# A change to a kernel

A Trainium2 kernel in Tile. Each change is traced through the code before it is run; then its result is given, and at the end why.

## The inputs

The reference program's inputs, by name, type and shape:

~~~text
x: float32 [64, 256, 256]
adj: int32 [64, 256, 256]
L0_gnn_W1: float32 [256, 256]
L0_gnn_a1: float32 [512, 1]
L0_gnn_W2: float32 [256, 256]
L0_gnn_a2: float32 [512, 1]
L0_gnn_w_ff1: float32 [256, 1024]
L0_gnn_b_ff1: float32 [1024]
L0_gnn_w_ff2: float32 [1024, 256]
L0_gnn_b_ff2: float32 [256]
L0_gnn_g_ln1: float32 [256]
L0_gnn_b_ln1: float32 [256]
L0_gnn_g_ln2: float32 [256]
L0_gnn_b_ln2: float32 [256]
L1_gnn_Wq: float32 [256, 256]
L1_gnn_bq: float32 [256]
L1_gnn_Wk: float32 [256, 256]
L1_gnn_bk: float32 [256]
L1_gnn_Wv: float32 [4, 256, 256]
L1_gnn_bv: float32 [4, 256]
L1_gnn_Wo: float32 [256, 256]
L1_gnn_bo: float32 [256]
L1_gnn_W1: float32 [256, 1024]
L1_gnn_b1: float32 [1024]
L1_gnn_W2: float32 [1024, 256]
L1_gnn_b2: float32 [256]
L1_gnn_g1: float32 [256]
L1_gnn_beta1: float32 [256]
L1_gnn_g2: float32 [256]
L1_gnn_beta2: float32 [256]
~~~

## The kernel

This version passes the check below. Parts that the changes do not touch are left out, as marked.

~~~python
import math
from contextlib import ExitStack
from itertools import chain
import concourse.bass as bass
import concourse.tile as tile
from concourse import mybir
from concourse.masks import make_identity
from concourse._compat import with_exitstack
F32 = mybir.dt.float32
I32 = mybir.dt.int32
U8 = mybir.dt.uint8
U32 = mybir.dt.uint32
AF = mybir.ActivationFunctionType
ALU = mybir.AluOpType
AX = mybir.AxisListType
P = 128
NEG = -9000000000000000.0
ALPHA = 0.2
EPS = 1e-5
SAFE = 1e25
STEEP = 30.0
SHIFT = 40.0
EVEN = 1e-37
HURRIED = 2
START = {"tensor": 12.0, "vector": 11.0, "scalar": 12.0, "gpsimd": 0.0, "sync": 40.0}
@with_exitstack
def two_layers(ctx: ExitStack, tc: tile.TileContext, t: dict, out: bass.AP, flag: bass.AP):
    nc = tc.nc
    B, N, D = out.shape
    NPAIR = B // 2
    KC = D // P
    FF = t["L0_gnn_w_ff1"].shape[1]
    NF = FF // P
    R = t["L1_gnn_Wv"].shape[0]
    H = 8
    DH = D // H
    HQ = P // DH
    SCALE = 1.0 / math.sqrt(DH)
    assert N == 256 and D == 256 and R == 4
    const = ctx.enter_context(tc.tile_pool(name="const", bufs=1))
    io = ctx.enter_context(tc.tile_pool(name="io", bufs=1))
    ident = const.tile([P, P], F32, name="ident")
    make_identity(nc, ident)
    shift = const.tile([P, 1], F32, name="shift")
    nc.vector.memset(shift, -SHIFT)
    mhalf = const.tile([P, 4], F32, name="mhalf")
    nc.vector.memset(mhalf, -0.5)
    ones = const.tile([P, DH], F32, name="ones")
    nc.vector.memset(ones, 1.0)
    reach = const.tile([P, NPAIR, 2 * KC], F32, name="reach")
    most = const.tile([P, NPAIR, 4], F32, name="most")
    steep = const.tile([P, NPAIR, 2], F32, name="steep")
    rises = [const.tile([P, 2, 32], F32, name=f"rise{n}") for n in range(2)]
    for rise in rises:
        nc.vector.memset(rise, 0.0)
    def weights(name, pool=const):
        w = t[name]
        kc, m = w.shape[0] // P, w.shape[1]
        s = pool.tile([P, kc, m], F32, name="w_" + name)
        nc.sync.dma_start(s, w.rearrange("(c p) m -> p c m", p=P))
        return s
    def on_all(name, n, pool=const):
        v = t[name]
        s = pool.tile([P, n], F32, name="b_" + name)
        nc.sync.dma_start(s, bass.AP(tensor=v.tensor, offset=v.offset, ap=[[0, P], [1, n]]))
        return s
    def column(name):
        s = const.tile([P, t[name].shape[1]], F32, name="c_" + name)
        nc.sync.dma_start(s, t[name])
        return s
    w12 = const.tile([P, KC, D + 4], F32, name="w12")
    with tc.tile_pool(name="setup", bufs=1) as setup, \
            tc.tile_pool(name="psetup", bufs=2, space=bass.MemoryType.PSUM) as psetup:
        w1T, a2 = weights("L0_gnn_W1T", setup), on_all("L0_gnn_a2", 2 * D, setup)
        right = setup.tile([P, KC, D + 4], F32, name="right")
        nc.sync.dma_start(right[:, :, :D], t["L0_gnn_W2"].rearrange("(c p) m -> p c m", p=P))
        nc.sync.dma_start(right[:, :, D + 2:], t["L0_gnn_a1c"])
        junk = setup.tile([P, D], F32, name="junk")
        for s in range(2):
# ... lines 80 to 83 left out
        for m in range(KC):
            pw = psetup.tile([P, 512], F32, name="pw")
# ... lines 86 to 89 left out
    work = ctx.enter_context(tc.tile_pool(name="work", bufs=1))
    small = ctx.enter_context(tc.tile_pool(name="small", bufs=4))
    scratch = ctx.enter_context(tc.tile_pool(name="scratch", bufs=4, space=bass.MemoryType.DRAM))
    psum = ctx.enter_context(tc.tile_pool(name="psum", bufs=8, space=bass.MemoryType.PSUM))
    def bank():
        return psum.tile([P, 512], F32, name="ps")
    engines = {"tensor": mybir.EngineType.PE, "vector": mybir.EngineType.DVE, "scalar": mybir.EngineType.Activation,
               "gpsimd": mybir.EngineType.Pool, "sync": mybir.EngineType.SP}
    clock = dict(START)
    waiting = {engine: [] for engine in engines if engine != "tensor"}
    alone = {}
    free = {name: [0.0] * n for name, n in (("bank", 8), ("a", 2 * HQ), ("m", 2 * HQ), ("h", 2 * HQ), ("yb", 2), ("yT", 3), ("yTa", 1),
                                             ("xT", 1), ("rows", 1), ("e", 2), ("adjT", 3), ("x", 4))}
    table = [None]
    class Event:
        def __init__(self):
            self.time, self.then = None, []
    def happens(event, time):
        event.time = time
        for piece in event.then:
            piece["missing"] -= 1
            piece["ready"] = max(piece["ready"], time)
            if not piece["missing"]:
                waiting[piece["engine"]].append(piece)
    def put(engine, us, emit, *events, rank=1, lag=0.15, function=None, needs=None, frees=(), event=None):
        piece = {"engine": engine, "us": us, "emit": emit, "rank": rank, "lag": lag, "function": function,
                 "needs": needs, "frees": frees, "event": event or Event(), "ready": 0.0, "missing": 0}
        for e in events:
            if e.time is None:
                piece["missing"] += 1
                e.then.append(piece)
            else:
                piece["ready"] = max(piece["ready"], e.time)
        if not piece["missing"]:
            waiting[engine].append(piece)
        return piece["event"]
    def frees_at(time, names):
        for name in names:
            free[name].append(time)
    def begins(engine, ready, needs, count=1):
        if needs:
            if len(free[needs]) < count:
                return None
            ready = max(ready, sorted(free[needs])[count - 1])
        return max(ready, clock[engine])
    def takes(needs, count=1):
        for _ in range(count if needs else 0):
            free[needs].remove(min(free[needs]))
    def at_time(us):
        event = Event()
        event.time = us
        return event
    def took(us):
        clock["tensor"] += us
        return at_time(clock["tensor"] + 0.15)
    last, seen = {}, [0]
    def keep_order():
        traced = nc.cur_bb.bb.instructions
        for ins in traced[seen[0]:]:
            if ins.engine in engines.values():
                if ins.engine in last:
                    tc.add_manual_dep(ins, last[ins.engine].name, mybir.DependencyInfo(
                        mybir.DependencyClass.NoSync, mybir.DependencyReason.DATA), reason="plan")
                last[ins.engine] = ins
        seen[0] = len(traced)
    def run(besides, ways, together):
        going, ways = [[besides, *next(besides)]], iter(ways)
        together += 1
        while True:
            while len(going) < together and (way := next(ways, None)) is not None:
                going.append([way, *next(way)])
            first = []
            for engine, pieces in waiting.items():
                times = [(at, n) for n, p in enumerate(pieces) if (at := begins(engine, p["ready"], p["needs"])) is not None]
                if times:
                    first.append((min(times)[0], engine, times))
            times = []
            for n, (way, events, name, banks, *more) in enumerate(going):
                if alone.get(name) in (None, way) and all(e.time is not None for e in events):
                    at = begins("tensor", max([e.time for e in events], default=0.0), "bank" if banks else None, banks)
                    for needs in more:
                        at = None if at is None else begins("tensor", at, needs)
                    if at is not None:
                        times.append((at, n))
            if times:
                first.append((min(times)[0], "tensor", times))
            if not first:
                assert not going
                return
            now, engine, times = min(first)
            able = [n for at, n in times if at <= now]
            clock[engine] = now
            if engine == "tensor":
                g = going[min(able, key=lambda n: (going[n][2] == "ff" or alone.get("ff") is going[n][0], n))]
                if g[2]:
                    alone[g[2]] = g[0]
                takes("bank", g[3])
                for needs in g[4:]:
                    takes(needs)
                step = next(g[0], None)
                if step is None:
                    together -= g[0] is besides
                    going.remove(g)
                else:
                    g[1:] = step
            else:
                piece = waiting[engine].pop(min(able, key=lambda n: (waiting[engine][n]["rank"], waiting[engine][n]["ready"])))
                takes(piece["needs"])
                if piece["function"] and piece["function"] != table[0]:
                    table[0] = piece["function"]
                    clock[engine] += 1.3
                piece["emit"]()
                clock[engine] += piece["us"]
                end = clock[engine] + piece["lag"]
                frees_at(end, piece["frees"])
                happens(piece["event"], end)
            keep_order()
    def done_with(name):
        del alone[name]
    def of_graph(b):
        return slice(2 * b, 2 * b + 2)
    def load(pair, at=None):
        to, rows = {}, slice(2 * pair, 2 * pair + 2)
        def xT():
            to["xT"] = io.tile([P, KC, 512], F32, name="xT")
            nc.sync.dma_start(to["xT"], t["xT"][pair].rearrange("(c p) b n -> p c (b n)", p=P))
        def adjT():
            to["adjT"] = io.tile([P, 4, N], I32, name="adjT", bufs=3)
            nc.sync.dma_start(to["adjT"], t["adjT"][rows].rearrange("b (c p) n -> p (b c) n", p=P))
        def x():
            to["x"] = io.tile([P, 4, D], F32, name="x", bufs=4)
            nc.sync.dma_start(to["x"], t["x"][rows].rearrange("b (c p) d -> p (b c) d", p=P))
        if at is None:
            return to, [put("sync", 0.5, emit, rank=3, lag=4.0, needs=emit.__name__) for emit in (xT, adjT, x)]
        for emit in (xT, adjT, x):
            takes(emit.__name__, free[emit.__name__] != [])
            emit()
        return to, [at_time(at)] * 3
    def addends(y, there, at, layer, pair):
        rise = rises[layer]
        ratio, at_home = small.tile([P, 4], F32, name="ratio"), {}
        of_kind = rise.rearrange("p j (n s) -> p n j s", n=4)[:, :, :, 0]
        def largest():
            nc.vector.tensor_reduce(steep[:, pair, layer:layer + 1], y[:, :, at:at + 2], axis=AX.XY, op=ALU.max,
                                    apply_absolute_value=True)
        def exps():
            e1 = y[:, :, at].rearrange("p (b j) -> p b j", b=2)
            nc.scalar.activation(of_kind[:, 0::2], e1, AF.Exp, bias=shift[:, 0:1])
            nc.scalar.activation(of_kind[:, 1::2], e1, AF.Exp, bias=shift[:, 0:1], scale=ALPHA)
            nc.scalar.activation(ratio, y[:, :, at + 1], AF.Exp, scale=ALPHA - 1.0)
        put("vector", 0.15, largest, *there, rank=3)
        there = put("scalar", 0.6, exps, *there, rank=0, function="exp")
        if pair < HURRIED:
            yield [there], None, 4, "rows"
            at_home["rows"] = rows = work.tile([P, 8, 4, 32], F32, name="rows")
            copied = []
            for n in range(4):
# ... lines 247 to 249 left out
                def copy(n=n, p=p):
                    nc.scalar.activation(rows[:, :, n], p[:, :N].rearrange("p (q c) -> p q c", q=8), AF.Copy)
                copied.append(put("scalar", 0.33, copy, took(0.3), rank=0, frees=["bank"]))
            return at_home, ratio, copied
        def turn():
            at_home["blocks"] = small.tile([P, 2, 32], F32, name="blocks", bufs=2)
            nc.vector.transpose(at_home["blocks"].rearrange("p j c -> p (j c)"), rise.rearrange("p j c -> p (j c)"))
        def store():
            at_home["row"] = scratch.tile([2, 16, 32], F32, name="row")
            nc.sync.dma_start(at_home["row"].rearrange("j q c -> q j c"), at_home["blocks"][0:P:8])
        def spread():
            at_home["rows"] = rows = work.tile([P, 8, 4, 32], F32, name="rows")
            nc.sync.dma_start(rows.rearrange("p q n c -> p (q n c)"),
                              at_home["row"].rearrange("j q c -> (j q c)").partition_broadcast(P))
        there = put("vector", 0.2, turn, there, rank=0)
        there = put("sync", 0.4, store, there, rank=0, lag=1.9)
        return at_home, ratio, [put("sync", 0.4, spread, there, rank=0, lag=3.8, needs="rows")]
    def gat_weights(y, at, at_home, ratio, there, to, empty, b):
        of = {}
        def weigh(j):
            k = 2 * b + j
            if j == 0:
                of["e"] = work.tile([P, 2, N], F32, name="e", bufs=2)
                of["sums"], of["rs"] = small.tile([P, 2], F32, name="sums"), small.tile([P, 2], F32, name="rs")
            e, sums, rs, rows = of["e"], of["sums"], of["rs"], at_home["rows"]
            nc.vector.scalar_tensor_tensor(e[:, j].rearrange("p (q c) -> p q c", q=8), rows[:, :, 2 * b + 1],
                                           ratio[:, k:k + 1], rows[:, :, 2 * b], op0=ALU.mult, op1=ALU.max)
            nc.vector.scalar_tensor_tensor(e[:, j], to["adjT"][:, k], empty[:, k:k + 1], e[:, j],
                                           op0=ALU.max, op1=ALU.min, accum_out=sums[:, j:j + 1])
            if j == 1:
                nc.vector.reciprocal(rs, sums)
        def scale():
            for j in range(2):
                k = 2 * b + j
                nc.scalar.activation(y[:, k, :at], y[:, k, :at], AF.Copy, scale=of["rs"][:, j:j + 1])
        there = put("vector", 0.9, lambda: weigh(0), *there, rank=0, needs="e")
        there = put("vector", 1.0, lambda: weigh(1), there, rank=0, frees=["rows"] * b)
        return of, put("scalar", 0.85, scale, there, rank=0)
    def gat_layers(pair, to, loads):
        yield loads[:1], "gat", 2
        empty = small.tile([P, 4], F32, name="empty")
        y = work.tile([P, 4, D + 4], F32, name="xw", bufs=2)
        def largest():
            nc.vector.tensor_reduce(most[:, pair], to["adjT"].bitcast(U32), axis=AX.X, op=ALU.max)
            nc.vector.tensor_scalar(empty, most[:, pair], 0.0, EVEN, ALU.is_le, ALU.mult)
        def evacuated(to, k, wide, ps):
            return put("scalar", 0.33, lambda: nc.scalar.activation(to[:, k, :wide], ps[:, :wide], AF.Copy),
                       took(0.88), frees=["bank"])
        emptied = put("vector", 1.35, largest, loads[1], rank=2)
        there = []
        for b in range(2):
            for j in range(2):
                k, ps = 2 * b + j, bank()
                for c in range(KC):
                    nc.tensor.matmul(ps[:, :D + 4], lhsT=to["xT"][:, c, k * P:(k + 1) * P], rhs=w12[:, c],
                                     start=c == 0, stop=c == KC - 1)
                there.append(evacuated(y, k, D + 4, ps))
            if b == 0:
                yield [], None, 2
        frees_at(clock["tensor"], ["xT"] * (pair > 0))
        at_home, ratio, there = yield from addends(y, there, D + 2, 0, pair)
        e = [gat_weights(y, D + 2, at_home, ratio, [emptied, *there], to, empty, b) for b in range(2)]
        there = []
        for b in range(2):
            yield [e[b][1], *([] if b or not pair else [through_gat[pair - 1]])], None, 2
            if b == 0:
                z = work.tile([P, 4, D + 4], F32, name="xw", bufs=2)
            for i in range(2):
                ps = bank()
                for j in range(2):
                    nc.tensor.matmul(ps[:, :D + 2], lhsT=e[b][0]["e"][:, j, i * P:(i + 1) * P], rhs=y[:, 2 * b + j, :D + 2],
                                     start=j == 0, stop=j == 1)
                there.append(evacuated(z, 2 * b + i, D + 2, ps))
            frees_at(clock["tensor"], ["e"])
        done_with("gat")
        at_home, ratio, there = yield from addends(z, there, D, 1, pair)
        e = [gat_weights(z, D, at_home, ratio, there, to, empty, b) for b in range(2)]
        normal = {}
        for b in range(2):
# ... lines 329 to 334 left out
            there = took(1.73)
            frees_at(there.time, ["e"])
            added = add_rows(to["x"], ps, b, there, loads[2])
            transposed(to["x"], layernorm(to["x"], ln[0], b, added, biased[0]), normal, b, pair, 0)
        happens(through_gat[pair], clock["tensor"])
        return normal
    def add_rows(y, p, b, *events):
        rows = y[:, of_graph(b), :].rearrange("p k d -> p (k d)")
        return put("vector", 0.6, lambda: nc.vector.tensor_tensor(rows, p, rows, ALU.add), *events, frees=["bank"])
    def layernorm(r, gb, b, *events):
        g, beta, _ = gb
        st = mv = rstd = None
        rows = [r[:, 2 * b + j, :] for j in range(2)]
        def statistics():
            nonlocal st, mv, rstd
            st, mv = small.tile([P, 2, 6], F32, name="st"), small.tile([P, 2, 2], F32, name="mv")
            rstd = small.tile([P, 2], F32, name="rstd")
            for j in range(2):
                nc.vector.bn_stats(st[:, j, :], rows[j])
                nc.vector.bn_aggr(mv[:, j, :], st[:, j, :])
            nc.vector.tensor_scalar(rstd, mv[:, :, 1], EPS, None, ALU.add)
        def centre():
            for j in range(2):
                nc.vector.scalar_tensor_tensor(rows[j], rows[j], mv[:, j, 0:1], g, op0=ALU.subtract, op1=ALU.mult)
        def scale():
            for j in range(2):
                nc.vector.scalar_tensor_tensor(rows[j], rows[j], rstd[:, j:j + 1], beta, op0=ALU.mult, op1=ALU.add)
        there = put("vector", 1.15, statistics, *events)
        power = put("gpsimd", 0.8, lambda: nc.gpsimd.tensor_tensor(rstd, rstd, mhalf[:, :2], ALU.pow), there)
        return put("vector", 0.8, scale, power, put("vector", 0.8, centre, there))
    def hurried(pair, stage):
        return (pair, stage) in ((0, 0), (1, 0), (NPAIR - 2, 2), (NPAIR - 1, 1), (NPAIR - 1, 2))
    def transposed(y, ready, to, b, pair, stage):
        if hurried(pair, stage):
            to[b] = ready
            return
        blocks = home = None
        def turn():
            nonlocal blocks
            blocks = work.tile([P, 8, 2, 32], F32, name="yb", bufs=2)
            nc.vector.transpose(blocks, y[:, of_graph(b), :].rearrange("p k (g i) -> p g k i", g=8))
        def store():
            nonlocal home
            home = scratch.tile([P, 512], F32, name="home")
            nc.sync.dma_start(home, blocks.rearrange("p g k i -> p (g k i)"))
        def gather():
            if b == 0:
                to["yT"] = work.tile([P, 2, 4, KC * 64], F32, name="yT", bufs=3)
            for q in range(4):
                nc.sync.dma_start(to["yT"][32 * q:32 * q + 32, b],
                                  home[:, 128 * q:128 * q + 128].rearrange("(a j) n -> j a n", a=4))
        there = put("vector", 0.65, turn, ready, needs="yb")
        there = put("sync", 0.4, store, there, lag=2.1, frees=["yb"])
        to[b] = put("sync", 1.75, gather, there, *([to[0]] if b else []), lag=2.1, needs=None if b else "yT")
    def transposed_on_tensor(y, to):
        for b in range(2):
            if b == 0:
                yield [to[b]], None, 1, "yT"
                to["yT"] = work.tile([P, 2, 4, KC * 64], F32, name="yT", bufs=3)
            else:
                yield [to[b]], None, 1
            p = bank()
            for c in range(KC):
                for j in range(2):
                    for q in range(4):
                        at = q * 64 + c * 32
                        nc.tensor.matmul(p[32 * q:32 * q + 32, c * N + j * P:c * N + (j + 1) * P],
                                         lhsT=y[:, 2 * b + j, at:at + 32], rhs=ident, start=True, stop=True)
            def copy(b=b, p=p):
                nc.scalar.activation(to["yT"][:, b].rearrange("p a (ck i) -> p ck a i", i=32),
                                     p.rearrange("p (ck a i) -> p ck a i", a=4, i=32), AF.Copy)
            to[b] = put("scalar", 0.55, copy, took(0.75), frees=["bank"])
    def feed_forward(y, normal, w, func, relieved, gb, pair, stage):
        w1, b1, w2 = w
        onwards = stage == 0
        if hurried(pair, stage):
            yield from transposed_on_tensor(y, normal)
        f = []
        for m in range(NF):
            if m == 0:
                yield [normal[0], normal[1]], "ff", 1
                yT = [normal["yT"].rearrange("p b a (c k i) -> p c k (b a) i", c=KC, k=2)[:, c] for c in range(KC)]
            else:
                yield [], None, 1
            p1 = bank()
            for c in range(KC):
                nc.tensor.matmul(p1, lhsT=w1[:, c, m * P:(m + 1) * P], rhs=yT[c],
                                 start=c == 0, stop=c == KC - 1)
            f.append(work.tile([P, 512], F32, name="ff", bufs=NF))
            there = put("scalar", 0.6, lambda m=m, p1=p1: nc.scalar.activation(f[m], p1, func, bias=b1[:, m:m + 1]),
                        took(1.72), relieved, function="gelu" if func == AF.Gelu else None, frees=["bank"])
            if m == NF - 2:
                before = there
        frees_at(clock["tensor"], ["yT"])
        for b in range(2):
            for j in range(2):
                k = 2 * b + j
                for half in range(2):
                    yield [before] if k + half == 0 else [], None, k % 2 == 0 and half == 0
                    if j == 0 and half == 0:
                        p2 = bank()
                    for m in range(half * NF // 2, (half + 1) * NF // 2):
                        nc.tensor.matmul(p2[:, j * D:(j + 1) * D], lhsT=f[m][:, (2 * j + b) * P:(2 * j + b + 1) * P],
                                         rhs=w2[:, m, :], start=m == 0, stop=m == NF - 1)
                    there = took(1.72)
            normal[b] = layernorm(y, gb, b, add_rows(y, p2, b, there), *([biased[1]] if onwards else []))
            if onwards:
                transposed(y, normal[b], normal, b, pair, 1)
        done_with("ff")
    def values(v, b, jc, yT):
        ps = bank()
        for c in range(KC):
            nc.tensor.matmul(ps, lhsT=yT[:, b, c, jc * P:(jc + 1) * P], rhs=wv[:, c].rearrange("p r m -> p (r m)"),
                             start=c == 0, stop=c == KC - 1)
        return put("vector", 0.6, lambda: nc.vector.tensor_tensor(v[:, jc], ps, bv, ALU.add), took(1.76), relieved[1],
                   rank=0, frees=["bank"])
    def projected(to, c, yT, w, bias, scale):
        ps = bank()
        for d in range(KC):
            nc.tensor.matmul(ps, lhsT=w[:, d, c * P:(c + 1) * P], rhs=yT[:, :, d, :], start=d == 0, stop=d == KC - 1)
        return put("scalar", 0.6, lambda: nc.scalar.activation(
            to[:, c, :], ps, AF.Identity, bias=bias[:, c:c + 1], scale=scale), took(1.72), relieved[1], frees=["bank"])
    def attention(y, normal, pair, adjT):
        if hurried(pair, 1):
            yield from transposed_on_tensor(y, normal)
        yT = None
        def in_one_piece(b):
            nonlocal yT
            if b == 0:
                yT = work.tile([P, 2, KC, N], F32, name="yTa")
            nc.scalar.activation(yT[:, b].rearrange("p c (k a i) -> p (c k) a i", k=2, a=4),
                                 normal["yT"][:, b].rearrange("p a (ck i) -> p ck a i", i=32), AF.Copy)
        there = put("scalar", 0.55, lambda: in_one_piece(0), normal[0], needs="yTa")
        yield [put("scalar", 0.55, lambda: in_one_piece(1), there, normal[1], frees=["yT"])], "attention", 1
        qT, kT, oT = (work.tile([P, KC, 512], F32, name=n) for n in ("qT", "kT", "oT"))
        v = [work.tile([P, 2, 2 * D], F32, name="v", bufs=2) for _ in range(2)]
        a, m, h = ([[None] * HQ for _ in range(4)] for _ in range(3))
        masked = []
        def scores(n):
            b, c = divmod(n, KC)
            ps = [bank() for _ in range(HQ)]
            for jc in range(2):
                at = b * N + jc * P
                for o in range(HQ):
                    rows = slice(o * DH, (o + 1) * DH)
                    nc.tensor.matmul(ps[o][:, jc * N:(jc + 1) * N], lhsT=kT[rows, c, at:at + P],
                                     rhs=qT[rows, c, b * N:(b + 1) * N], start=True, stop=True)
            there = took(1.08)
            adj = adjT[:, of_graph(b), :].rearrange("p k n -> p (k n)")
            def weight(o):
                a[n][o] = work.tile([P, 512], F32, name="a", bufs=2 * HQ)
                nc.scalar.activation(a[n][o], ps[o], AF.Exp)
            def mask(o):
                m[n][o] = work.tile([P, 512], F32, name="m", bufs=2 * HQ)
                nc.vector.tensor_tensor(m[n][o], a[n][o], adj, ALU.mult)
            def halves(o):
                h[n][o] = work.tile([P, N], F32, name="h", bufs=2 * HQ)
                nc.vector.tensor_tensor(h[n][o], a[n][o][:, :N], a[n][o][:, N:], ALU.add)
# ... lines 493 to 496 left out
        def products(n):
# ... lines 498 to 509 left out
            s, to = work.tile([P, N], F32, name="s", bufs=2), oT[:, c, b * N:(b + 1) * N]
            def check():
                nc.vector.scalar_tensor_tensor(s, po[:, N:], 1.0, s, op0=ALU.mult, op1=ALU.add,
                                               accum_out=reach[:, pair, n:n + 1])
# ... lines 514 to 517 left out
        def into_rows(b):
            ps = bank()
            for j in range(2):
                k = 2 * b + j
                for c in range(KC):
                    nc.tensor.matmul(ps[:, j * D:(j + 1) * D], lhsT=oT[:, c, k * P:(k + 1) * P], rhs=wo[:, c, :],
                                     start=c == 0, stop=c == KC - 1)
            transposed(y, layernorm(y, ln[2], b, add_rows(y, ps, b, took(1.74)), biased[2]), normal, b, pair, 2)
        ready = [[projected(qT, 0, yT, wq, bqs, SCALE)], []]
# ... lines 527 to 557 left out
    def layernorm_weights(g, beta, more=None):
        if more:
            passing = work.tile([P, 512], F32, name="ff", bufs=NF)[:, :D]
            v = t[more]
            nc.sync.dma_start(passing, bass.AP(tensor=v.tensor, offset=v.offset, ap=[[0, P], [1, D]]))
            more = passing, column(more + "c")
        return on_all(g, D), on_all(beta, D), more
    landed = {name: at_time(us) for name, us in (("ln0", 14.0), ("ff0", 23.0), ("attention", 38.0), ("ff1", 45.0))}
    loaded = {0: load(0, 11.0)}
    ln = [layernorm_weights("L0_gnn_g_ln1", "L0_gnn_b_ln1", "L0_gnn_b_ff2")]
    ff0 = (weights("L0_gnn_w_ff1p"), column("L0_gnn_b_ff1"), weights("L0_gnn_w_ff2"))
    loaded[1] = load(1, 26.0)
    ln.append(layernorm_weights("L0_gnn_g_ln2", "L0_gnn_b_ln2", "L1_gnn_bo"))
    wq, wk = weights("L1_gnn_Wqp"), weights("L1_gnn_Wkp")
    wv = const.tile([P, KC, 2, D], F32, name="wv")
    for c in range(KC):
        nc.sync.dma_start(wv[:, c], t["L1_gnn_Wvp"][:2, c * P:(c + 1) * P, :].rearrange("r p m -> p r m"))
    bq, bk, bv = column("L1_gnn_bq"), column("L1_gnn_bk"), on_all("L1_gnn_bv", 2 * D)
    bqs = const.tile([P, KC], F32, name="bqs")
    wo = weights("L1_gnn_Wo")
    ln.append(layernorm_weights("L1_gnn_g1", "L1_gnn_beta1", "L1_gnn_b2"))
    ff1 = (weights("L1_gnn_W1p"), column("L1_gnn_b1"), weights("L1_gnn_W2"))
    ln.append(layernorm_weights("L1_gnn_g2", "L1_gnn_beta2"))
    biased = [put("vector", 0.4, lambda gbm=gbm: nc.vector.tensor_tensor(gbm[1], gbm[1], gbm[2][0], ALU.add), landed[name])
              for gbm, name in zip(ln, ("ln0", "attention", "attention"))]
    differences = [put("vector", 0.4, lambda v=v: nc.vector.tensor_tensor(v[:, 1], v[:, 1], v[:, 0], ALU.subtract),
                       landed["attention"]) for v in (wv[:, 0], wv[:, 1], bv.rearrange("p (r m) -> p r m", r=2))]
    relieved, through_gat = [Event() for _ in range(3)], [Event() for _ in range(NPAIR)]
    def relieve(bias, w, more):
        p = bank()
        of = w.shape[-1] // P
        for m in range(of):
            for c in range(KC):
                nc.tensor.matmul(p[:, m:m + 1], lhsT=w[:, c, m * P:(m + 1) * P], rhs=more[1][:, c:c + 1],
                                 start=c == 0, stop=c == KC - 1)
        return put("vector", 0.15, lambda: nc.vector.tensor_tensor(bias, bias, p[:, :of], ALU.subtract),
                   took(of * 0.22), frees=["bank"])
    def relieve_values(more):
        p = bank()
        for c in range(KC):
            nc.tensor.matmul(p, lhsT=more[1][:, c:c + 1].to_broadcast([P, P]),
                             rhs=wv[:, c].rearrange("p r m -> p (r m)"), start=c == 0, stop=c == KC - 1)
        return put("vector", 0.7, lambda: nc.vector.tensor_tensor(bv, bv, p, ALU.subtract), took(1.72), frees=["bank"])
    def reliefs():
        yield [landed["ff0"]], None, 1
        put("vector", 0.0, lambda: None, relieve(ff0[1], ff0[0], ln[0][2]), event=relieved[0])
        yield [landed["attention"], *differences], None, 3
        there = [relieve(bq, wq, ln[1][2]), relieve(bk, wk, ln[1][2]), relieve_values(ln[1][2])]
        put("vector", 0.15, lambda: nc.vector.tensor_scalar(bqs, bq, SCALE, None, ALU.mult), *there, event=relieved[1])
        yield [landed["ff1"]], None, 1
        put("vector", 0.0, lambda: None, relieve(ff1[1], ff1[0], ln[2][2]), event=relieved[2])
    def whole_way(pair):
        to, loads = loaded.pop(pair)
        if pair + 1 < NPAIR and pair + 1 not in loaded:
            loaded[pair + 1] = load(pair + 1)
        normal = yield from gat_layers(pair, to, loads)
        yield from feed_forward(to["x"], normal, ff0, AF.Relu, relieved[0], ln[1], pair, 0)
        yield from attention(to["x"], normal, pair, to["adjT"])
        yield from feed_forward(to["x"], normal, ff1, AF.Gelu, relieved[2], ln[3], pair, 2)
        put("sync", 0.4, lambda: nc.sync.dma_start(
            out[2 * pair:2 * pair + 2].rearrange("b (c p) d -> p (b c) d", p=P), to["x"]),
            normal[0], normal[1], rank=2, lag=3.0, frees=["x"])
    run(reliefs(), (whole_way(pair) for pair in range(NPAIR)), 3)
    ranges = ((reach, NPAIR * 4, N * SAFE), (most, NPAIR * 4, 1.0), (steep, NPAIR * 2, STEEP))
    count = const.tile([P, len(ranges)], F32, name="count")
    for n, (found, width, most_allowed) in enumerate(ranges):
        kept = const.tile([P, width], F32, name=f"kept{n}")
        nc.vector.tensor_scalar(kept, found.rearrange("p a b -> p (a b)"), most_allowed, None, ALU.is_le,
                                ALU.add, accum_out=count[:, n:n + 1])
    total = bank()
    nc.tensor.matmul(total[:1, :len(ranges)], lhsT=ones[:, :1], rhs=count, start=True, stop=True)
    all_of_them = const.tile([1, 1], F32, name="all_of_them")
    nc.vector.tensor_reduce(all_of_them, total[:1, :len(ranges)], axis=AX.X, op=ALU.add)
    nc.vector.tensor_scalar(flag, all_of_them, P * sum(w for _, w, _ in ranges) - 0.5, None, ALU.is_lt)
@with_exitstack
def any_inputs(ctx: ExitStack, tc: tile.TileContext, t: dict, out: bass.AP):
    nc = tc.nc
    B, N, D = out.shape
    NPAIR = B // 2
    KC = D // P
    FF = t["L0_gnn_w_ff1"].shape[1]
    NF = FF // P
    R = t["L1_gnn_Wv"].shape[0]
    H = 8
    DH = D // H
    HQ = P // DH
    SCALE = 1.0 / math.sqrt(DH)
    assert N == 256 and D == 256 and R == 4
    const = ctx.enter_context(tc.tile_pool(name="const", bufs=1))
    io = ctx.enter_context(tc.tile_pool(name="io", bufs=1))
    def load(pair):
        rows = bass.ds(2 * pair, 2)
        xT = io.tile([P, KC, 512], F32, name="xT")
        nc.sync.dma_start(xT, t["xT"][bass.ds(pair, 1)].rearrange("a (c p) b n -> p (a c) (b n)", p=P))
        adjT = io.tile([P, 4, N], I32, name="adjT")
        nc.sync.dma_start(adjT, t["adjT"][rows].rearrange("b (c p) n -> p (b c) n", p=P))
        x = io.tile([P, 4, D], F32, name="x")
        nc.sync.dma_start(x, t["x"][rows].rearrange("b (c p) d -> p (b c) d", p=P))
        return xT, adjT, x
    loaded = {}
    ident = const.tile([P, P], F32, name="ident")
    make_identity(nc, ident)
    neg = const.tile([P, 1], F32, name="neg")
    nc.vector.memset(neg, NEG)
    mhalf = const.tile([P, 4], F32, name="mhalf")
    nc.vector.memset(mhalf, -0.5)
    def weights(name):
        w = t[name]
        kc, m = w.shape[0] // P, w.shape[1]
        s = const.tile([P, kc, m], F32, name="w_" + name)
        nc.sync.dma_start(s, w.rearrange("(c p) m -> p c m", p=P))
        return s
    def on_all(name, n, pool=const):
        v = t[name]
        s = pool.tile([P, n], F32, name="b_" + name)
        nc.sync.dma_start(s, bass.AP(tensor=v.tensor, offset=v.offset, ap=[[0, P], [1, n]]))
        return s
    def column(name):
        s = const.tile([P, t[name].shape[1]], F32, name="c_" + name)
        nc.sync.dma_start(s, t[name])
        return s
    def gat_weights(w_name, a_name, setup):
        w = weights(w_name)
        a = on_all(a_name, 2 * D, setup)
        wa = const.tile([P, 2, KC, 1], F32, name="wa_" + w_name)
        junk = setup.tile([P, D], F32, name="junk")
        for s in range(2):
            for c in range(KC):
                nc.vector.scalar_tensor_tensor(
                    junk, w[:, c, :], 1.0, a[:, s * D:(s + 1) * D], op0=ALU.mult, op1=ALU.mult,
                    accum_out=wa[:, s, c, :])
        wide = const.tile([P, KC, P], F32, name="wide_" + w_name)
        for c in range(KC):
            nc.vector.tensor_copy(wide[:, c, :], wa[:, 0, c, :].to_broadcast([P, P]))
        return w, wide, wa[:, 1]
    with tc.tile_pool(name="setup", bufs=1) as setup:
# ... lines 694 to 700 left out
    wv = const.tile([P, KC, R, D], F32, name="wv")
# ... lines 702 to 704 left out
    bqs = const.tile([P, KC], F32, name="bqs")
# ... lines 706 to 708 left out
    work = ctx.enter_context(tc.tile_pool(name="work", bufs=1))
    small = ctx.enter_context(tc.tile_pool(name="small", bufs=4))
    psum = ctx.enter_context(tc.tile_pool(name="psum", bufs=8, space=bass.MemoryType.PSUM))
    def bank():
        return psum.tile([P, 512], F32, name="ps")
    def gat_attention(aT, gw, masked):
# ... lines 715 to 723 left out
        wh2 = small.tile([P, 4], F32, name="wh2")
        nc.vector.tensor_copy(wh2, p2[:, :4])
        e = work.tile([P, 4, N], F32, name="e")
# ... lines 727 to 733 left out
        nm = small.tile([P, 4], F32, name="nm")
        nc.vector.tensor_reduce(nm, e, axis=AX.X, op=ALU.max, negate=True)
        sums = small.tile([P, 4], F32, name="sums")
# ... lines 737 to 739 left out
        rs = small.tile([P, 4], F32, name="rs")
        nc.vector.reciprocal(rs, sums)
        wh = work.tile([P, 4, D], F32, name="wh")
# ... lines 743 to 754 left out
    def layernorm(r, gb):
        g, b = gb
        st = small.tile([P, 4, 6], F32, name="st")
        mv = small.tile([P, 4, 2], F32, name="mv")
# ... lines 759 to 761 left out
        rstd = small.tile([P, 4], F32, name="rstd")
# ... lines 763 to 770 left out
    def transposed(y, name):
        yT = work.tile([P, KC, 512], F32, name=name)
        for c in range(KC):
            pt = bank()
            for k in range(4):
                nc.tensor.transpose(pt[:, k * P:(k + 1) * P], y[:, k, c * P:(c + 1) * P], ident)
            nc.scalar.activation(yT[:, c, :], pt, AF.Copy)
        return yT
    def rows_tile():
        return work.tile([P, 4, D], F32, name="y", bufs=4)
    def add_to_all(y, b):
        for k in range(4):
            nc.gpsimd.tensor_tensor(y[:, k, :], y[:, k, :], b, ALU.add)
    def add_rows(r, p, y, b):
        s = slice(2 * b, 2 * b + 2)
        nc.vector.tensor_tensor(r[:, s, :].rearrange("p k d -> p (k d)"), p,
                                y[:, s, :].rearrange("p k d -> p (k d)"), ALU.add)
    def feed_forward(y, w, func):
        w1, b1, w2, b2 = w
        yT = transposed(y, "yT")
        yield
        add_to_all(y, b2)
        f = []
        for m in range(NF):
            p1 = bank()
            for c in range(KC):
                nc.tensor.matmul(p1, lhsT=w1[:, c, m * P:(m + 1) * P], rhs=yT[:, c, :],
                                 start=c == 0, stop=c == KC - 1)
            h = work.tile([P, 512], F32, name="ff", bufs=NF)
            nc.scalar.activation(h, p1, func, bias=b1[:, m:m + 1])
            f.append(h)
            if m % 2:
                yield
        r = rows_tile()
        for b in range(2):
            p2 = bank()
            for j in range(2):
                k = 2 * b + j
                for m in range(NF):
                    nc.tensor.matmul(p2[:, j * D:(j + 1) * D], lhsT=f[m][:, k * P:(k + 1) * P], rhs=w2[:, m, :],
                                     start=m == 0, stop=m == NF - 1)
                yield
            add_rows(r, p2, y, b)
        return r
    def head_softmax(b, h, qT, kT):
        c, o = divmod(h, HQ)
        rows = slice(o * DH, (o + 1) * DH)
# ... lines 818 to 822 left out
        nm = small.tile([P, 2], F32, name="hnm")
        nc.vector.tensor_reduce(nm, ps.rearrange("p (i n) -> p i n", i=2), axis=AX.X, op=ALU.max, negate=True)
        sums = small.tile([P, 2], F32, name="hsum")
        a = work.tile([P, 2, N], F32, name="a", bufs=3)
# ... lines 827 to 830 left out
    def head_divide(a, sums):
        rs = small.tile([P, 2], F32, name="hrs")
        nc.vector.reciprocal(rs, sums)
        for ic in range(2):
            nc.vector.tensor_scalar(a[:, ic, :], a[:, ic, :], rs[:, ic:ic + 1], None, ALU.mult)
    def head_masked(b, a, adjT):
        pt = bank()
        for jc in range(2):
            for ic in range(2):
                nc.tensor.transpose(pt[:, jc * N + ic * P:jc * N + (ic + 1) * P], a[:, ic, jc * P:(jc + 1) * P], ident)
        of = adjT[:, 2 * b:2 * b + 2, :].rearrange("p k n -> p (k n)")
        ms = []
        for r in range(R):
            m = work.tile([P, 512], F32, name="m", bufs=R * HQ + 2)
            nc.vector.scalar_tensor_tensor(m, of, float(r), pt, op0=ALU.is_equal, op1=ALU.mult)
            ms.append(m)
        return ms
    def values(b, yT):
        v = work.tile([P, 2, R * D], F32, name="v")
# ... lines 850 to 860 left out
    def queries_and_keys(yT):
        both = []
        for w, bias, scale, name in ((wq, bqs, SCALE, "qT"), (wk, bk, 1.0, "kT")):
            to = work.tile([P, KC, 512], F32, name=name)
            for f in range(KC):
                ps = bank()
                for c in range(KC):
                    nc.tensor.matmul(ps, lhsT=w[:, c, f * P:(f + 1) * P], rhs=yT[:, c, :],
                                     start=c == 0, stop=c == KC - 1)
                nc.scalar.activation(to[:, f, :], ps, AF.Identity, bias=bias[:, f:f + 1], scale=scale)
            both.append(to)
        return both
    def relational_attention(y, adjT):
        yT = transposed(y, "yTa")
        add_to_all(y, bo)
        qT, kT = queries_and_keys(yT)
        oT = work.tile([P, KC, 512], F32, name="oT")
        heads = [(b, h) for b in range(2) for h in range(H)]
        v, ms, due, last = values(0, yT), [], [], None
        def products(b, q, r, v, ms, po):
            for jc in range(2):
                for o in range(HQ):
                    at = r * D + (q * HQ + o) * DH
                    nc.tensor.matmul(po[o * DH:(o + 1) * DH, :N], lhsT=v[:, jc, at:at + DH],
                                     rhs=ms[o][r][:, jc * N:(jc + 1) * N],
                                     start=r == 0 and jc == 0, stop=r == R - 1 and jc == 1)
            if r == R - 1:
                nc.scalar.activation(oT[:, q, b * N:(b + 1) * N], po[:, :N], AF.Copy)
# ... lines 889 to 909 left out
    def projected(oT, y):
        r = rows_tile()
        for b in range(2):
            ps = bank()
            for j in range(2):
                k = 2 * b + j
                for c in range(KC):
                    nc.tensor.matmul(ps[:, j * D:(j + 1) * D], lhsT=oT[:, c, k * P:(k + 1) * P], rhs=wo[:, c, :],
                                     start=c == 0, stop=c == KC - 1)
            add_rows(r, ps, y, b)
        return r
    rows, attended = {}, {}
    def gat_layers(pair):
        xT, adjT, x = loaded[pair]
        masked = work.tile([P, 4 * N], U8, name="masked")
        nc.vector.tensor_scalar(masked, adjT.rearrange("p k n -> p (k n)"), 0.0, None, ALU.is_le)
        e, wh = yield from gat_attention(xT, gat1, masked)
        hT = work.tile([P, KC, 512], F32, name="hT")
# ... lines 928 to 946 left out
        rows[pair] = r
    def then_ff(pair):
        yield from layernorm(rows[pair], ln[0])
        rows[pair] = yield from feed_forward(rows[pair], ff0, AF.Relu)
        yield from layernorm(rows[pair], ln[1])
    def attention(pair):
        attended[pair] = yield from relational_attention(rows[pair], loaded[pair][1])
    def then_out(pair, i):
        r = projected(attended.pop(pair), rows.pop(pair))
        yield
        yield from layernorm(r, ln[2])
        r = yield from feed_forward(r, ff1, AF.Gelu)
        yield from layernorm(r, ln[3])
        nc.sync.dma_start(out[bass.ds(2 * i, 2)].rearrange("b (c p) d -> p (b c) d", p=P), r)
# ... lines 961 to 964 left out
def program(tc: tile.TileContext, t: dict, out: bass.AP):
    nc = tc.nc
    with tc.tile_pool(name="verdict", bufs=1) as verdict:
        flag = verdict.tile([1, 1], I32, name="flag")
        two_layers(tc, t, out, flag)
        with tc.If(nc.values_load(flag) > 0):
            any_inputs(tc, t, out)
_COLUMNS = ("L0_gnn_b_ff1", "L1_gnn_bq", "L1_gnn_bk", "L1_gnn_b1")
_BY_TRANSPOSED_ROWS = ("L0_gnn_w_ff1", "L1_gnn_Wq", "L1_gnn_Wk", "L1_gnn_Wv", "L1_gnn_W1")
_ROWS_AND_COLUMNS = ("L0_gnn_b_ff2", "L1_gnn_bo", "L1_gnn_b2")
def kernel(**inputs):
# ... lines 976 to 979 left out
    B, N, D = x.shape
# ... lines 981 to 994 left out
    aps = {k: nc.dram_tensor(f"in_{k}", v.shape, mybir.dt.from_np(v.dtype), kind="ExternalInput").ap()
           for k, v in laid.items()}
    out = nc.dram_tensor("out", (B, N, D), F32, kind="ExternalOutput").ap()
# ... lines 998 to 1002 left out
~~~

## The check

Each version is built for the chip and then run in the instruction-level simulator with its race detector on. The run must end, and the outputs must be finite and agree with the reference within bounds. A version can fail by a data race, a semaphore race, a deadlock, NaN or inf, wrong values, a read of memory that it has not written, or a refusal by the build. The simulator fills memory that was never written with NaN and refuses most reads of bytes that still belong to an earlier tile. Tile gives a tile its slot at its first write; tiles of one tag take their slots in the order in which the code first writes them, while other ready work may be reordered; a deadlock over slots is found when the kernel is built.

## Change 1, to the kernel above

~~~diff
--- before.py
+++ after.py
@@ -22,6 +22,7 @@
 SHIFT = 40.0
 EVEN = 1e-37
 HURRIED = 2
+SLACK = 1.5
 START = {"tensor": 12.0, "vector": 11.0, "scalar": 12.0, "gpsimd": 0.0, "sync": 40.0}
 @with_exitstack
 def two_layers(ctx: ExitStack, tc: tile.TileContext, t: dict, out: bass.AP, flag: bass.AP):
@@ -100,7 +101,7 @@
     alone = {}
     free = {name: [0.0] * n for name, n in (("bank", 8), ("a", 2 * HQ), ("m", 2 * HQ), ("h", 2 * HQ), ("yb", 2), ("yT", 3), ("yTa", 1),
                                              ("xT", 1), ("rows", 1), ("e", 2), ("adjT", 3), ("x", 4))}
-    table = [None]
+    table, moved = [None], [START["sync"]]
     class Event:
         def __init__(self):
             self.time, self.then = None, []
@@ -111,8 +112,8 @@
             piece["ready"] = max(piece["ready"], time)
             if not piece["missing"]:
                 waiting[piece["engine"]].append(piece)
-    def put(engine, us, emit, *events, rank=1, lag=0.15, function=None, needs=None, frees=(), event=None):
-        piece = {"engine": engine, "us": us, "emit": emit, "rank": rank, "lag": lag, "function": function,
+    def put(engine, us, emit, *events, rank=1, lag=0.15, kb=0, function=None, needs=None, frees=(), event=None):
+        piece = {"engine": engine, "us": us, "emit": emit, "rank": rank, "lag": lag, "kb": kb, "function": function,
                  "needs": needs, "frees": frees, "event": event or Event(), "ready": 0.0, "missing": 0}
         for e in events:
             if e.time is None:
@@ -126,12 +127,12 @@
     def frees_at(time, names):
         for name in names:
             free[name].append(time)
-    def begins(engine, ready, needs, count=1):
+    def begins(ready, needs, count=1):
         if needs:
             if len(free[needs]) < count:
                 return None
             ready = max(ready, sorted(free[needs])[count - 1])
-        return max(ready, clock[engine])
+        return ready
     def takes(needs, count=1):
         for _ in range(count if needs else 0):
             free[needs].remove(min(free[needs]))
@@ -160,19 +161,19 @@
                 going.append([way, *next(way)])
             first = []
             for engine, pieces in waiting.items():
-                times = [(at, n) for n, p in enumerate(pieces) if (at := begins(engine, p["ready"], p["needs"])) is not None]
+                times = [(at, n) for n, p in enumerate(pieces) if (at := begins(p["ready"], p["needs"])) is not None]
                 if times:
-                    first.append((min(times)[0], engine, times))
+                    first.append((max(min(times)[0], clock[engine]), engine, times))
             times = []
             for n, (way, events, name, banks, *more) in enumerate(going):
                 if alone.get(name) in (None, way) and all(e.time is not None for e in events):
-                    at = begins("tensor", max([e.time for e in events], default=0.0), "bank" if banks else None, banks)
+                    at = begins(max([e.time for e in events], default=0.0), "bank" if banks else None, banks)
                     for needs in more:
-                        at = None if at is None else begins("tensor", at, needs)
+                        at = None if at is None else begins(at, needs)
                     if at is not None:
                         times.append((at, n))
             if times:
-                first.append((min(times)[0], "tensor", times))
+                first.append((max(min(times)[0], clock["tensor"]), "tensor", times))
             if not first:
                 assert not going
                 return
@@ -180,7 +181,9 @@
             able = [n for at, n in times if at <= now]
             clock[engine] = now
             if engine == "tensor":
-                g = going[min(able, key=lambda n: (going[n][2] == "ff" or alone.get("ff") is going[n][0], n))]
+                sure = [n for at, n in times if at <= now - SLACK]
+                g = going[min(sure, key=lambda n: (going[n][2] == "ff" or alone.get("ff") is going[n][0], n))
+                          if sure else min(times)[1]]
                 if g[2]:
                     alone[g[2]] = g[0]
                 takes("bank", g[3])
@@ -201,6 +204,9 @@
                 piece["emit"]()
                 clock[engine] += piece["us"]
                 end = clock[engine] + piece["lag"]
+                if piece["kb"]:
+                    moved[0] = max(moved[0], clock[engine]) + piece["kb"] / 380.0
+                    end = moved[0] + piece["lag"]
                 frees_at(end, piece["frees"])
                 happens(piece["event"], end)
             keep_order()
@@ -220,7 +226,7 @@
             to["x"] = io.tile([P, 4, D], F32, name="x", bufs=4)
             nc.sync.dma_start(to["x"], t["x"][rows].rearrange("b (c p) d -> p (b c) d", p=P))
         if at is None:
-            return to, [put("sync", 0.5, emit, rank=3, lag=4.0, needs=emit.__name__) for emit in (xT, adjT, x)]
+            return to, [put("sync", 0.45, emit, rank=3, lag=2.3, kb=512, needs=emit.__name__) for emit in (xT, adjT, x)]
         for emit in (xT, adjT, x):
             takes(emit.__name__, free[emit.__name__] != [])
             emit()
@@ -262,8 +268,8 @@
             nc.sync.dma_start(rows.rearrange("p q n c -> p (q n c)"),
                               at_home["row"].rearrange("j q c -> (j q c)").partition_broadcast(P))
         there = put("vector", 0.2, turn, there, rank=0)
-        there = put("sync", 0.4, store, there, rank=0, lag=1.9)
-        return at_home, ratio, [put("sync", 0.4, spread, there, rank=0, lag=3.8, needs="rows")]
+        there = put("sync", 0.4, store, there, rank=0, lag=1.6, kb=4)
+        return at_home, ratio, [put("sync", 0.4, spread, there, rank=0, lag=2.0, kb=512, needs="rows")]
     def gat_weights(y, at, at_home, ratio, there, to, empty, b):
         of = {}
         def weigh(j):
@@ -384,8 +390,8 @@
                 nc.sync.dma_start(to["yT"][32 * q:32 * q + 32, b],
                                   home[:, 128 * q:128 * q + 128].rearrange("(a j) n -> j a n", a=4))
         there = put("vector", 0.65, turn, ready, needs="yb")
-        there = put("sync", 0.4, store, there, lag=2.1, frees=["yb"])
-        to[b] = put("sync", 1.75, gather, there, *([to[0]] if b else []), lag=2.1, needs=None if b else "yT")
+        there = put("sync", 0.4, store, there, lag=1.3, kb=256, frees=["yb"])
+        to[b] = put("sync", 1.75, gather, there, *([to[0]] if b else []), lag=1.7, kb=64, needs=None if b else "yT")
     def transposed_on_tensor(y, to):
         for b in range(2):
             if b == 0:
@@ -616,7 +622,7 @@
         yield from feed_forward(to["x"], normal, ff1, AF.Gelu, relieved[2], ln[3], pair, 2)
         put("sync", 0.4, lambda: nc.sync.dma_start(
             out[2 * pair:2 * pair + 2].rearrange("b (c p) d -> p (b c) d", p=P), to["x"]),
-            normal[0], normal[1], rank=2, lag=3.0, frees=["x"])
+            normal[0], normal[1], rank=2, lag=1.8, kb=512, frees=["x"])
     run(reliefs(), (whole_way(pair) for pair in range(NPAIR)), 3)
     ranges = ((reach, NPAIR * 4, N * SAFE), (most, NPAIR * 4, 1.0), (steep, NPAIR * 2, STEEP))
     count = const.tile([P, len(ranges)], F32, name="count")
~~~

### Trace

1. The diff, hunk by hunk.
- `SLACK = 1.5`: a new Python constant.
- `moved = [START["sync"]]`: a planner clock starting at 40.0.
- `put` gains `kb`, stored in the piece.
- `begins` loses `engine` and the max with `clock[engine]`.
- `run`: the max with the clock moves into `first.append`.
- The tensor choice now uses `sure`, else `min(times)[1]`.
- `end` for pieces with `kb` follows `moved`.
- New `us` on `load`; new `lag`, `kb` on `load`, on `store`/`spread` in `addends`, on `store`/`gather` in `transposed`, and on the output DMA. Tags touched through `needs`/`frees`: xT, adjT, x, rows, yb, yT.
No access pattern, shape, `bufs`, engine or semaphore changes. Only the order of tracing changes.

2. Do all callers of `begins` match the new signature? The three printed calls, all in `run`, are changed: `begins(p["ready"], p["needs"])`, `begins(max(...), "bank" if banks else None, banks)`, `begins(at, needs)`. Each `put` with `kb=` names it as a keyword, and `piece["kb"]` defaults to 0. The left-out lines of addends, scores, products, attention and gat_layers decide whether another caller exists; none is printed.

3. Is the choice for non-tensor engines the same? Before: at = max(ready, clock). With clock 50 and ready 45, 48, 52: at = 50, 50, 52, now = 50, able = first two. After: at = 45, 48, 52, now = max(45, 50) = 50, able = first two. With clock 40: now = 45, able = the first, in both versions. `able` always holds the minimum, so `min(able, ...)` has an argument.

4. The tensor choice. With clock 100 and at = 97, 99.2, 101: now = 100, `sure` = {97}, so the first is taken although 99.2 might have had priority before. With clock 90: now = 97, `sure` is empty, and `min(times)[1]` is the index with at = 97. Can a way be chosen that may not run? Both branches draw from `times`, which is filled only under `alone.get(name) in (None, way) and all(e.time is not None ...)` and with `at is not None`. So `takes("bank", g[3])` finds its tokens, since `len(free[needs]) < count` returned None otherwise. At the start, `reliefs` waits on 23.0 and way 0 on `at_time(11.0)` with clock 12.0: `sure` needs at ≤ 10.5, is empty, and the earliest (11.0, way 0) runs.

5. `moved` arithmetic. A load traced at sync clock 40.0: clock 40.45, moved = 40.45 + 512/380 = 41.80, end 44.10. The next: clock 40.9, moved 43.14, end 45.44. The third: 44.49, end 46.79. Every `end` is finite and later than the piece's own start, so events still come after their causes.

6. Is a reader ever traced before its writer? `put` holds a piece until `happens` has fired for each event, and `happens(piece["event"], end)` runs after `piece["emit"]()`. A shorter `lag` changes a number, not that chain: `gather` waits on `store`, `spread` on `store`, `weigh(0)` on `spread`. Dependencies not carried by a direct event need a look.
- `to["x"]` at feed_forward: reached through `add_rows(..., loads[2])`.
- `to["adjT"]` in `mask`: `largest` waited on `loads[1]`, and `emptied` precedes `weigh`, far upstream.
- `rises[layer]`, shared by all pairs: could `exps` of pair p+1 be traced before `turn` of pair p? Layer 0 is read before `done_with("gat")`, because the `e[b][1]` yields lie downstream of `turn`, and pair p+1 cannot take "gat" earlier. For layer 1, pair p+1 writes `z` only after `through_gat[pair - 1]`, fired at the end of pair p's `gat_layers`, after its weights. Both are closed by events, whatever the times.
- Second feed-forward matmuls wait on `[before]` only, the activation for m = NF-2. Does f[NF-1] get written before the second half reads it? The f activations have equal rank, and scalar pops by (rank, ready). After the first half, `took(1.72)` moves the tensor clock on 1.72; the last activation is ready 0.15 after its matmul and follows `before`. The second half begins at least 0.15 + 1.72 after `before` ends. A rank-0 scalar piece of another pair may come between: `scale` 0.85, `exps` 0.6 plus a 1.3 table switch. `run` traces in order of start time, so two or more such pieces in that window would trace the read first and give an unwritten read. This margin depends on the plan, and the plan changes. The full schedule cannot be formed from the printed lines.

7. Slot deadlock: `keep_order` fixes each engine's order with `add_manual_dep`, so a first write without a free slot deadlocks if the slot's last reader comes later on a blocking queue. Tags with tokens are safe structurally, as the token returns only after the last reader is traced: yb by `store` (`frees=["yb"]`), x by the output DMA, e by `frees_at(..., ["e"])`, yT after the first matmuls or `in_one_piece(1)`, banks by the evacuation. Counts match `bufs`: bank 8, yb 2, yT 3, e 2, adjT 3, x 4, rows 1. For rows, one token is taken per `addends` and `["rows"] * b` returns one. For xT, `load(0)` takes the token, `load(1)` takes none, and `(pair > 0)` skips one release, which balances.

8. Tags without tokens. `xw` (2) is guarded by "gat" and `through_gat` as far as its matmuls go: y of pair p+1 reuses y of pair p, read by them before `done_with("gat")`; `largest` in `addends` (rank 3) also reads it, and no later step waits for that piece. The `ff` tiles of `feed_forward` are guarded by "ff"; qT, kT, oT and v by "attention", released in left-out lines. Both `store` and `gather` have rank 1 on sync, ordered by ready time. A `gather` for b = 0 can stall on `needs="yT"` while `store`s pass it. yT has three tokens for three ways, each holding at most one, so that stall does not last. Each needs a `turn` behind a layernorm of 2.75 on vector, so a backlog near 10 would be required; three loads add 4.0. The `small` tags (4 slots, `blocks` 2) see at most two tiles per way per step: `mv` and `rstd` could reach six in principle, but `statistics`, `centre` and `scale` follow closely on vector.

9. Can the planner stall at `assert not going`? Ways hold "gat", "ff" or "attention" while waiting for tokens. Banks return through pieces that need at most a, m or h tokens. The rows token could be held by pair p+1 layer 0 while pair p layer 1 needs it; `weigh` releases it given an e token, which tensor steps return. That interleaving is possible and is not closed structurally: the holder's b = 0 tensor step needs `through_gat[pair - 1]` as well as banks.

10. Races: no explicit semaphore appears, and Tile derives waits from traced accesses, including the DRAM tiles `home` and `row`. The Trainium skill (PSUM — Partial Sum Buffer) warns of row tiles sharing a bank; `scores` gives each `o` its own `ps[o]`.

11. Weighing. No fault is certain. Possible ones depend on the new plan: the f[NF-1] read in step 6, then an untracked-tag deadlock in step 8. The riskiest reordered access is the `rows` and `rises` reuse across pairs, closed by `needs="rows"` and `through_gat[pair - 1]`. The forecast is a pass.

Verdict before the run: it passes the check (chance of passing: 80 in 100).

### Result

The version read memory that it had not written, or went out of bounds.

~~~text
RuntimeError: Attempt to read data for sbuf tensor ff_23102 (id: 4174) accessed memory that's potentially conflicting with
  - ff_22431 (line 429, id: 4062)
~~~

## Trying a fix

Step 6 found it: `ff_23102` is read while its bytes still belong to `ff_22431`, a tile made at `f.append` (line 429), because the second half waits on `before`, never on f[NF-1]. That half must wait for the last activation's event; retuned times cannot promise it.

~~~diff
--- before.py
+++ after.py
@@ -432,4 +432,5 @@
             if m == NF - 2:
                 before = there
+        written = there
         frees_at(clock["tensor"], ["yT"])
         for b in range(2):
@@ -437,5 +438,5 @@
                 k = 2 * b + j
                 for half in range(2):
-                    yield [before] if k + half == 0 else [], None, k % 2 == 0 and half == 0
+                    yield [(before, written)[half]] if k == 0 else [], None, k % 2 == 0 and half == 0
                     if j == 0 and half == 0:
                         p2 = bank()
~~~

The event `written` fires only after the last activation is traced, so every product that reads f[NF-1] follows its write, in all feed-forwards. The activation needs no token, so waiting with one bank held cannot stall the planner. The wait can shift the order of tracing, and the tags of `small` still have no tokens; a slot deadlock there, or a timing assumption in left-out lines, remains the smaller risk. Chance of passing: 84 in 100.

The patched version passed the check.

The pass confirms the cause and the patch cures it: `written` puts the last activation ahead of the second half's matmuls. The planner now holds back the whole second half of k = 0, of which only the product with f[NF-1] needs the wait; this orders the tracing and gives up no part of the change. The build met no slot deadlock, but this proves nothing for other plans. The patched version was not run on a chip.

## Why change 1 failed

The check refuses most reads of bytes that still belong to an earlier tile. Before the change only the plan's timing protected these lines: the key took the "ff" way last among `able`, so another ready way could run between the halves. A chip would be harmed too: the code issues the read before the write, so stale activations enter `p2` (not run).

The trace in hindsight. Step 6 found the read but misjudged the margin: "two or more such pieces in that window would trace the read first". Its own numbers show that one can suffice. The window is 0.15 + 1.72 = 1.87, and `exps` after a Gelu costs 0.6 + 1.3 = 1.9.

Step 4 asked "Can a way be chosen that may not run?" and did not run a step with empty events. `default=0.0`, with the clock no longer inside `begins`, puts the second half of k = 0 in `sure` every time it is offered, while ways ready within the last 1.5 are left out. Against those ways the key that ranked "ff" last no longer helps. That ties the change to the unguarded read, though this hunk was not run apart from the new lags.

Step 11 listed this read first among possible faults, yet named `rows` and `rises` as riskiest and forecast a pass with no line closing `f[NF-1]`.

The slot deadlock that step 8 weighed was not met. The patched version leaves the tags without tokens as they were, and it builds.

To carry over. When a change alters the timing or selection rule of a planner that decides trace order, list every read that no event ties to its writer and run the new rule on those steps, empty-event steps first. A read protected only by a timing margin may be traced before its write once the plan moves, so the margin has to be shown again or replaced by an event.
